# A change to a kernel

A Trainium2 kernel in raw Bass. Each change is traced through the code before it is run; then its result is given, and at the end why.

## The inputs

The reference program's inputs, by name, type and shape:

~~~text
r_dense_features: float32 [2048, 128]
ids: int32 [2048, 26]
tbl_0: float32 [12500, 128]
tbl_1: float32 [1000, 128]
tbl_2: float32 [12500, 128]
tbl_3: float32 [1000, 128]
tbl_4: float32 [125000, 128]
tbl_5: float32 [1000, 128]
tbl_6: float32 [1000, 128]
tbl_7: float32 [1000, 128]
tbl_8: float32 [1000, 128]
tbl_9: float32 [1000, 128]
tbl_10: float32 [12500, 128]
tbl_11: float32 [1000, 128]
tbl_12: float32 [12500, 128]
tbl_13: float32 [1000, 128]
tbl_14: float32 [12500, 128]
tbl_15: float32 [1250, 128]
tbl_16: float32 [1250, 128]
tbl_17: float32 [12500, 128]
tbl_18: float32 [1250, 128]
tbl_19: float32 [1000, 128]
tbl_20: float32 [12500, 128]
tbl_21: float32 [1000, 128]
tbl_22: float32 [12500, 128]
tbl_23: float32 [1250, 128]
tbl_24: float32 [12500, 128]
tbl_25: float32 [1000, 128]
W_top1: float32 [607, 512]
b_top1: float32 [512]
W_top2: float32 [512, 256]
b_top2: float32 [256]
W_top3: float32 [256, 1]
~~~

## The kernel

This version passes the check below. Lines that stand in the diff are not repeated here, as marked.

~~~python
from contextlib import ExitStack
import concourse.bass as bass
from concourse import mybir
F32 = mybir.dt.float32
F32R = mybir.dt.float32r
I32 = mybir.dt.int32
ALU = mybir.AluOpType
ACT = mybir.ActivationFunctionType
P = 128
QUAD = 32
PER = P // QUAD
TILES = 2
BANK = 512
NUM_TABLES = 26
SELECTED = [3, 5, 7, 9, 11, 13, 6, 8]
def runs(features):
    out, i = [], 0
    while i < len(features):
        step = features[i + 1] - features[i] if i + 1 < len(features) else 1
        n = 1
        while i + n < len(features) and features[i + n] - features[i + n - 1] == step:
            n += 1
        out.append((i, features[i], step, n))
        i += n
    return out
def dlrm_kernel(nc: bass.Bass, dense, ids, selected_ids, tables, W1, b1, W2, b2, W3, out):
    B, D = dense.shape
    NT = len(tables)
    F = NT + 1
    H1, H2 = W1.shape[1], W2.shape[1]
    PAIRS = F * (F - 1) // 2
    MACRO = TILES * P
    NM = B // MACRO
    KC = next(k for k in range(1, 9) if PAIRS % k == 0 and PAIRS // k <= P)
    KP = PAIRS // KC
# ... lines 36 to 67 stand in the diff
    Q_H1 = Q_CHUNK + KC
    Q_H2 = Q_H1 + N1
    Q_Y = Q_H2 + N2
    T_USES = Q_Y + 1
    assert T_USES % 2 == 0
    with ExitStack() as ctx:
        def sb(name, shape, dt=F32):
            return ctx.enter_context(nc.sbuf_tensor(name, shape, dt))
        def ps(name, shape):
            return ctx.enter_context(nc.psum_tensor(name, shape, F32))
        def sem(name):
            return ctx.enter_context(nc.semaphore(name))
        ident = sb("ident", [P, P])
        ids_sb = sb("ids_sb", [P, B // P, NT], I32)
        idx = [sb(f"idx{t}", [P, NT], I32) for t in range(TILES)]
        rows = [sb(f"rows{t}", [P, len(gathered_features), D]) for t in range(TILES)]
        x = [sb(f"x{t}", [D, P, QUAD]) for t in range(TILES)]
        dense_new = sb("dense_new", [D, PER, GROUPS])
# ... lines 86 to 111 stand in the diff
        hot = [sb(f"hot{i}", [VK, VC, MACRO], F32R) for i in range(HOTS)]
        picked = sb("picked", [D, NS, MACRO])
        x_ps = [ps(f"x_ps{i}", [P, 4, P]) for i in range(2)]
        gram_ps = [ps(f"gram_ps{i}", [P, UNIT_BANKS, BANK]) for i in range(2)]
        tail_ps = [ps(f"tail_ps{i}", [P, BANK]) for i in range(2)]
        ids_loaded = sem("ids_loaded")
        dense_loaded = [sem(f"dense_loaded{t}") for t in range(TILES)]
        weights_loaded = sem("weights_loaded")
        raw_loaded = [sem(f"raw_loaded{i}") for i in range(RAWS)]
        hi_ready = sem("hi_ready")
        lo_ready = sem("lo_ready")
        ids_all_loaded = [sem(f"ids_all_loaded{h}") for h in range(2)]
        iota_ready = sem("iota_ready")
        rows_ready = sem("rows_ready")
        ident_ready = sem("ident_ready")
        pads_ready = sem("pads_ready")
        w_summed = sem("w_summed")
        w_hi_ready = [sem("w_hi_ready_act"), sem("w_hi_ready_dve")]
# ... lines 130 to 136 stand in the diff
        joined = [sem(f"joined{t}") for t in range(TILES)]
        dense_hi_kept = sem("dense_hi_kept")
        dense_kept = sem("dense_kept")
        pairs_hi_moved = sem("pairs_hi_moved")
        h1_moved = sem("h1_moved")
        h1_split = sem("h1_split")
        gram_filled = sem("gram_filled")
        gram_moved = [sem("gram_moved_act"), sem("gram_moved_dve")]
        tail_begun = sem("tail_begun")
        tail_filled = sem("tail_filled")
        tail_moved = [sem(f"tail_moved{i}") for i in range(2)]
        stored = sem("stored")
        def wait(eng, s, value):
            if not isinstance(value, int) or value > 0:
                eng.wait_ge(s, value)
        block = ctx.enter_context(nc.Block())
        @block.sync
        def _(sp):
# ... lines 155 to 190 stand in the diff
            sp.wait_ge(stored, 16)
        @block.gpsimd
        def _(pool):
            def gather(m, t):
                tile = m * TILES + t
                pool.tensor_copy(idx[t][:], ids_sb[:, tile, :]).then_inc(idx_ready, 1)
# ... lines 197 to 203 stand in the diff
                                out=rows[t][:, i, :], out_offset=None, in_=tables[f - 1],
                                in_offset=bass.IndirectOffsetOnAxis(ap=idx[t][:, f - 1:f], axis=0),
                            ).then_inc(gathered[t][g], 16)
                        i += 1
            pool.iota(row_i[:], pattern=[[1, VC]], base=0, channel_multiplier=VC).then_inc(iota_ready, 1)
            pool.memset(ident[:], 0.0).then_inc(ident_ready, 1)
            pool.wait_ge(ident_ready, 1)
            pool.affine_select(out=ident[:], in_=ident[:], compare_op=ALU.not_equal, fill=1.0, base=0,
                               pattern=[[-1, P]], channel_multiplier=1).then_inc(ident_ready, 1)
            pool.wait_ge(ids_loaded, 16)
            for t in range(TILES):
# ... lines 215 to 221 stand in the diff
            def x_bank(m, k):
# ... lines 223 to 244 stand in the diff
                    for part in (table_hi, table_lo):
                        last = pe.matmul(bank, part[j][:, c, :], hot[j % HOTS][:, c, :],
# ... lines 247 to 285 stand in the diff
                        last = pe.transpose(bank[0:KP, s * GROUPS:(s + 1) * GROUPS],
                                            pairs[:, s, c * KP:(c + 1) * KP], ident[0:GROUPS, 0:GROUPS])
                    last.then_inc(tail_filled, 1)
            def product(bank, operands):
                steps = [(w[a], v[b]) for w, v in operands for a, b in ((0, 0), (0, 1), (1, 0))]
# ... lines 291 to 312 stand in the diff
                for s in range(PER):
                    for c in range(N2):
                        last = pe.matmul(bank[0:GROUPS, s:s + 1], h2[:, c, s * GROUPS:(s + 1) * GROUPS],
# ... lines 316 to 368 stand in the diff
                rows_s = slice(QUAD * s, QUAD * (s + 1))
                src = gram_ps[k % 2][rows_s, :, 0:PER_BANK * SW]
                src = src.rearrange("p b (i s f) -> p b i s f", s=PER, f=F)[:, :, :, s, :]
                dst = gram[rows_s, :, k * UNIT:(k + 1) * UNIT]
                last = copy(dst.rearrange("p f (b i) -> p b i f", b=UNIT_BANKS), src)
            return last
        def pair_columns(copy, q):
            for j, f0 in enumerate(pair_banks[q]):
                for i in range(2):
                    f = f0 + i
                    block_f = tail_ps[q % 2][i * GROUPS:(i + 1) * GROUPS, j * P:(j + 1) * P]
                    n = F - 1 - f
                    last = copy(pairs[:, :, first_pair[f]:first_pair[f] + n],
                                block_f.rearrange("p (s f) -> p s f", f=QUAD)[:, :, f + 1:F])
            return last
        @block.scalar
# ... lines 385 to 393 stand in the diff
                        copy(dense_new[:, :, t * QUAD:(t + 1) * QUAD],
                             x_ps[k % 2][:, 0, :].rearrange("p (g s) -> p s g", s=PER))
                    for i, f, step, n in runs(features):
# ... lines 397 to 405 stand in the diff
            def join(m, t):
                wait(act, gram_filled, (m - 1) * (TILES * UNITS) + (t + 1) * UNITS)
                for i in range(2):
                    act.wait_ge(x_moved[i], x_base(m) // 2)
                for i, f, step, n in runs(selected_features):
# ... lines 411 to 510 stand in the diff
            def copy(dst, src):
                return dve.tensor_copy(dst, src)
            def low_part(lo, whole, hi):
                return dve.tensor_tensor(lo, whole, hi.bitcast(F32), ALU.subtract)
# ... lines 515 to 528 stand in the diff
                    if c % HALF == HALF - 1:
                        last.then_inc(hot_ready, 1)
            def keep_dense(m):
                dve.wait_ge(dense_hi_kept, m + 1)
                low_part(dense_t[1][:], dense_new[:], dense_t[0][:]).then_inc(dense_kept, 1)
# ... lines 534 to 617 stand in the diff
        + ["W_top1", "b_top1", "W_top2", "b_top2", "W_top3"])
def kernel(**inputs):
    import numpy as _np
    import concourse.bacc as _bacc
    from concourse import mybir as _mybir
    from concourse.bass_utils import run_bass_kernel_spmd as _run
    nc = _bacc.Bacc("TRN2", target_bir_lowering=False, num_devices=1)
    given = {name: _np.ascontiguousarray(inputs[name]) for name in _INS}
    given["selected_ids"] = _np.ascontiguousarray(given["ids"].T[SELECTED])
    arrays, aps = {}, {}
    for name, a in given.items():
        arrays[f"in_{name}_dram"] = a
        aps[name] = nc.dram_tensor(f"in_{name}_dram", a.shape, _mybir.dt.from_np(a.dtype), kind="ExternalInput").ap()
    batch = inputs["r_dense_features"].shape[0]
    out = nc.dram_tensor("out_0_dram", (batch, 1), _mybir.dt.float32, kind="ExternalOutput").ap()
    dlrm_kernel(nc, aps["r_dense_features"], aps["ids"], aps["selected_ids"],
                [aps[f"tbl_{f}"] for f in range(NUM_TABLES)],
                aps["W_top1"], aps["b_top1"], aps["W_top2"], aps["b_top2"], aps["W_top3"], out)
    r = _run(nc, [arrays], core_ids=[0])
    return r.results[0]["out_0_dram"]
~~~

## The check

Each version is built for the chip and then run in the instruction-level simulator with its race detector on. The run must end, and the outputs must be finite and agree with the reference within bounds. A version can fail by a data race, a semaphore race, a deadlock, NaN or inf, wrong values, a read of memory that it has not written, or a refusal by the build. The simulator fills memory that was never written with NaN and refuses most reads of bytes that still belong to an earlier tile.

## Change 1, to the kernel above

~~~diff
--- before.py
+++ after.py
@@ -36,32 +36,47 @@
     N1, N2 = H1 // P, H2 // P
     GROUPS = MACRO // PER
     first_pair = [f * F - f * (f + 1) // 2 for f in range(F)]
-    assert D == P and F <= QUAD and MACRO <= BANK
+    assert D == P and F <= QUAD and MACRO <= BANK and (N1, N2) == (4, 2)
     NS = len(SELECTED)
     SROWS = tables[SELECTED[0]].shape[0]
     VC = 8
     VK = SROWS // VC
     assert all(tables[f].shape[0] == SROWS for f in SELECTED) and VK * VC == SROWS and VK <= P
     HALF = VC // 2
+    ID_PARTS = [range(0, (NS + 1) // 2), range((NS + 1) // 2, NS)]
     HOTS = 2
     RAWS = P * QUAD // (VC * D)
-    assert (KC + 2) * H1 + N1 * H2 <= P * QUAD
     PARTS = ("hi", "lo")
     selected_features = [f + 1 for f in SELECTED]
     gathered_features = [f for f in range(F) if f not in selected_features]
-    feature_groups = [gathered_features[i:i + 4] for i in range(0, len(gathered_features), 4)]
-    NG = len(feature_groups)
     assert gathered_features[0] == 0
+    quads = [gathered_features[i:i + 4] for i in range(0, len(gathered_features), 4)]
+    if NS % 2:
+        feature_groups = [quads, quads[:-1] + [quads[-1][:2], quads[-1][2:]]]
+    else:
+        feature_groups = [quads, quads]
     UNIT_BANKS = 2
     PER_BANK = 4
     UNIT = UNIT_BANKS * PER_BANK
     UNITS = P // PER // UNIT
     SW = PER * F
-    EARLY = NS // 2
-    X_USES = TILES * NG + NS
-    assert NS % 2 == 0 and X_USES % 2 == 0
+    def x_order(ahead):
+        def group(t, g0, g1=None):
+            return [("rows", t, g) for g in range(len(feature_groups[t]))[g0:g1]]
+        def table(*js):
+            return [("table", j) for j in js if j < NS and ahead]
+        return (group(0, 0, 2) + table(0) + group(0, 2, 4) + table(1) + group(0, 4) + table(2)
+                + group(1, 0, 4) + table(3) + group(1, 4) + table(4, 5, 6, 7))
+    X_USES = len(x_order(True))
+    assert X_USES % 2 == 0
     def x_base(m):
         return m * X_USES + NS
+    def x_use(m, *step):
+        if isinstance(m, int) and m < 0:
+            return X_USES - NS + step[1]
+        return x_order(not isinstance(m, int) or m < NM - 1).index(step)
+    def x_last(m, t):
+        return x_use(m, "rows", t, len(feature_groups[t]) - 1)
     assert F % 2 == 1 and 2 * GROUPS == P
     pair_banks = [list(range(f, min(f + 8, F - 1), 2)) for f in range(0, F - 1, 8)]
     Q_CHUNK = len(pair_banks)
@@ -86,26 +101,27 @@
         dense_t = [sb(f"dense_t_{part}", [D, PER, GROUPS], F32R) for part in PARTS]
         gram = sb("gram", [P, F, GROUPS])
         pairs = sb("pairs", [GROUPS, PER, PAIRS])
-        pairs_t = [sb(f"pairs_t_{part}", [KP, KC, MACRO], F32R) for part in PARTS]
+        pairs_t = sb("pairs_t", [KP, 2, KC, MACRO], F32R)
         w1d = [sb(f"w1d_{part}", [P, H1], F32R) for part in PARTS]
         w1p = [sb(f"w1p_{part}", [KP, KC, H1], F32R) for part in PARTS]
         w2 = [sb(f"w2_{part}", [P, N1, H2], F32R) for part in PARTS]
         w3 = sb("w3", [P, N2])
         bias1 = sb("bias1", [P, N1])
         bias2 = sb("bias2", [P, N2])
-        h1_new = [sb(f"h1_new{i}", [P, MACRO]) for i in range(2)]
-        h1 = [sb(f"h1_{part}", [P, N1, MACRO], F32R) for part in PARTS]
+        h1_new = sb("h1_new", [P, 2, MACRO])
+        h1 = sb("h1", [P, 2, N1, MACRO], F32R)
         h2 = sb("h2", [P, N2, MACRO])
         y = sb("y", [GROUPS, NM, PER])
         table_hi = [sb(f"table_hi{j}", [VK, VC, D], F32R) for j in range(NS)]
         table_lo = [sb(f"table_lo{j}", [VK, VC, D], F32R) for j in range(NS)]
-        x_flat = [x[t][:].rearrange("d b f -> d (b f)") for t in range(TILES)]
-        table_raw = [x_flat[0][0:VK, i * VC * D:(i + 1) * VC * D].rearrange("k (c d) -> k c d", c=VC)
-                     for i in range(RAWS)]
-        w1p_raw = x_flat[1][0:KP, 0:KC * H1].rearrange("k (c n) -> k c n", c=KC)
-        w1a_raw = x_flat[1][:, KC * H1:(KC + 1) * H1]
-        w1b_raw = x_flat[1][:, (KC + 1) * H1:(KC + 2) * H1]
-        w2_raw = x_flat[1][:, (KC + 2) * H1:(KC + 2) * H1 + N1 * H2].rearrange("p (c n) -> p c n", c=N1)
+        x_flat = x[1][:].rearrange("d b f -> d (b f)")
+        RAW = VC * D
+        table_raw = [x_flat[0:VK, i * RAW:(i + 1) * RAW].rearrange("k (c d) -> k c d", c=VC) for i in range(RAWS)]
+        w2_raw = x_flat[:, 0:N1 * H2].rearrange("p (c n) -> p c n", c=N1)
+        w1p_raw = x_flat[0:KP, RAW:RAW + KC * H1].rearrange("k (c n) -> k c n", c=KC)
+        w1a_raw = h1_new[:].rearrange("p a b -> p (a b)")
+        w1b_raw = h2[:].rearrange("p c b -> p (c b)")
+        assert NS >= RAWS >= 3 and N1 * H2 <= RAW and KC * H1 <= 2 * RAW and 2 * MACRO == H1 == N2 * MACRO
         row_i = sb("row_i", [P, VC], I32)
         row_f = sb("row_f", [P, VC])
         ids_all = sb("ids_all", [P, NS, MACRO], I32)
@@ -130,7 +146,7 @@
         w_lo_ready = sem("w_lo_ready")
         idx_ready = sem("idx_ready")
         gathers_begun = sem("gathers_begun")
-        gathered = [[sem(f"gathered{t}_{g}") for g in range(NG)] for t in range(TILES)]
+        gathered = [[sem(f"gathered{t}_{g}") for g in range(len(feature_groups[t]))] for t in range(TILES)]
         hot_ready = sem("hot_ready")
         x_filled = sem("x_filled")
         x_moved = [sem(f"x_moved{i}") for i in range(2)]
@@ -155,36 +171,41 @@
             def load_dense(m, t):
                 sp.dma_start(rows[t][:, 0, :], dense[bass.ds((m * TILES + t) * P, P), :]).then_inc(dense_loaded[t], 16)
             def load_ids_all(m, h):
-                js = slice(h * NS // 2, (h + 1) * NS // 2)
+                js = slice(ID_PARTS[h][0], ID_PARTS[h][-1] + 1)
                 src = selected_ids[js, bass.ds(m * MACRO, MACRO)]
                 sp.dma_start(ids_all[:, js, :], src.partition_broadcast(P)).then_inc(ids_all_loaded[h], 16)
             sp.dma_start(ids_sb[:], ids.rearrange("(t p) f -> p t f", p=P)).then_inc(ids_loaded, 16)
+            load_ids_all(0, 0)
             for j in range(NS):
                 if j >= RAWS:
                     sp.wait_ge(hi_ready, j - RAWS + 1)
                     sp.wait_ge(lo_ready, j - RAWS + 1)
                 src = tables[SELECTED[j]].rearrange("(k c) d -> k c d", c=VC)
                 sp.dma_start(table_raw[j % RAWS], src).then_inc(raw_loaded[j % RAWS], 16)
-                if j < 2:
-                    load_ids_all(0, j)
-                elif j < 4:
-                    load_dense(0, j - 2)
+                if j == 0:
+                    load_ids_all(0, 1)
+                elif j <= TILES:
+                    load_dense(0, j - 1)
             sp.dma_start(w1a_raw, W1[0:D, :]).then_inc(weights_loaded, 16)
             sp.dma_start(w1b_raw, W1[D + PAIRS:, :]).then_inc(weights_loaded, 16)
-            sp.dma_start(w1p_raw, W1[D:D + PAIRS, :].rearrange("(c k) n -> k c n", k=KP)).then_inc(weights_loaded, 16)
-            sp.dma_start(w2_raw, W2.rearrange("(c p) n -> p c n", p=P)).then_inc(weights_loaded, 16)
             sp.dma_start(w3[:], W3.rearrange("(c p) o -> p (c o)", p=P),
                          allow_slow_non_contiguous=True).then_inc(weights_loaded, 16)
             sp.dma_start(bias1[:], b1.rearrange("(c p) -> p c", p=P),
                          allow_slow_non_contiguous=True).then_inc(weights_loaded, 16)
             sp.dma_start(bias2[:], b2.rearrange("(c p) -> p c", p=P),
                          allow_slow_non_contiguous=True).then_inc(weights_loaded, 16)
+            for n, (raw, src) in enumerate(((w2_raw, W2.rearrange("(c p) n -> p c n", p=P)),
+                                            (w1p_raw, W1[D:D + PAIRS, :].rearrange("(c k) n -> k c n", k=KP)))):
+                taken = max(j for j in range(NS) if j % RAWS in ((0,), (1, 2))[n]) + 1
+                sp.wait_ge(hi_ready, taken)
+                sp.wait_ge(lo_ready, taken)
+                sp.dma_start(raw, src).then_inc(weights_loaded, 16)
             with sp.Fori(1, NM) as m:
                 for h in range(2):
-                    sp.wait_ge(hot_ready, (m - 1) * (2 * NS) + NS * (h + 1))
+                    sp.wait_ge(hot_ready, (m - 1) * (2 * NS) + 2 * (ID_PARTS[h][-1] + 1))
                     load_ids_all(m, h)
                 for t in range(TILES):
-                    sp.wait_ge(x_filled, x_base(m - 1) + (t + 1) * NG + t * EARLY)
+                    sp.wait_ge(x_filled, x_base(m - 1) + x_last(m - 1, t) + 1)
                     load_dense(m, t)
             sp.wait_ge(tail_moved[Q_Y % 2], 1 + T_USES // 2 * NM)
             sp.dma_start(out.rearrange("(m g s) o -> g m (s o)", m=NM, s=PER), y[:]).then_inc(stored, 16)
@@ -197,7 +218,7 @@
                 pool.wait_ge(idx_ready, tile + 1)
                 pool.sem_inc(gathers_begun, 1)
                 i = 0
-                for g, features in enumerate(feature_groups):
+                for g, features in enumerate(feature_groups[t]):
                     for f in features:
                         if f > 0:
                             pool.indirect_dma_start(
@@ -215,7 +236,7 @@
                 gather(0, t)
             with pool.Fori(1, NM) as m:
                 for t in range(TILES):
-                    pool.wait_ge(x_filled, x_base(m - 1) + (t + 1) * NG + t * EARLY)
+                    pool.wait_ge(x_filled, x_base(m - 1) + x_last(m - 1, t) + 1)
                     gather(m, t)
         @block.tensor
         def _(pe):
@@ -223,22 +244,23 @@
                 n = x_base(m) // 2 + k // 2
                 wait(pe, x_moved[k % 2], n)
                 return x_ps[k % 2]
-            def transposes(m, t, k0):
-                i = 0
-                for g, features in enumerate(feature_groups):
+            def transposes(m, t, g0, g1):
+                for g in range(g0, g1):
+                    features = feature_groups[t][g]
                     pe.wait_ge(gathered[t][g], (m + 1) * 16 * sum(f > 0 for f in features))
                     if features[0] == 0:
                         pe.wait_ge(dense_loaded[t], (m + 1) * 16)
-                    bank = x_bank(m, k0 + g)
-                    for j in range(len(features)):
-                        last = pe.transpose(bank[:, j, :], rows[t][:, i, :], ident[:])
-                        i += 1
+                    bank = x_bank(m, x_use(m, "rows", t, g))
+                    for j, f in enumerate(features):
+                        last = pe.transpose(bank[:, j, :], rows[t][:, gathered_features.index(f), :], ident[:])
                     last.then_inc(x_filled, 1)
-            def select(m, j, k):
+            def select(m, j):
+                if j >= NS:
+                    return
                 if isinstance(m, int) and m < 0:
                     pe.wait_ge(hi_ready, j + 1)
                     pe.wait_ge(lo_ready, j + 1)
-                bank = x_bank(m, k)[:].rearrange("p a b -> p (a b)")[:, 0:MACRO]
+                bank = x_bank(m, x_use(m, "table", j))[:].rearrange("p a b -> p (a b)")[:, 0:MACRO]
                 for c in range(VC):
                     if c % HALF == 0:
                         pe.wait_ge(hot_ready, (m + 1) * (2 * NS) + (2 * j + c // HALF + 1))
@@ -247,39 +269,42 @@
                                          start=(c == 0 and part is table_hi),
                                          stop=(c == VC - 1 and part is table_lo))
                 last.then_inc(x_filled, 1)
-            def gram_products(m, t, u0, u1, k_end):
-                if u0 == 0:
+            def gram_products(m, t, u):
+                if u == 0:
+                    if isinstance(m, int) and m == 0:
+                        pe.wait_ge(pads_ready, t + 1)
                     for i in range(2):
-                        pe.wait_ge(x_moved[i], x_base(m) // 2 + (k_end + 1 - i) // 2)
+                        pe.wait_ge(x_moved[i], x_base(m) // 2 + (x_last(m, t) + 2 - i) // 2)
                     pe.wait_ge(joined[t], m + 1)
-                for u in range(u0, u1):
-                    k = t * UNITS + u
-                    for e in range(2):
-                        wait(pe, gram_moved[e], m * (TILES * UNITS) + (k - 1))
-                    for i in range(UNIT):
-                        a = PER * (u * UNIT + i)
-                        last = pe.matmul(
-                            gram_ps[k % 2][:, i // PER_BANK, (i % PER_BANK) * SW:(i % PER_BANK + 1) * SW],
-                            x[t][:, a:a + PER, :], x[t][:, a:a + PER, 0:F], start=True, stop=True)
-                    last.then_inc(gram_filled, 1)
+                k = t * UNITS + u
+                for e in range(2):
+                    wait(pe, gram_moved[e], m * (TILES * UNITS) + (k - 1))
+                for i in range(UNIT):
+                    a = PER * (u * UNIT + i)
+                    last = pe.matmul(
+                        gram_ps[k % 2][:, i // PER_BANK, (i % PER_BANK) * SW:(i % PER_BANK + 1) * SW],
+                        x[t][:, a:a + PER, :], x[t][:, a:a + PER, 0:F], start=True, stop=True)
+                last.then_inc(gram_filled, 1)
             def tail_bank(m, q):
                 pe.wait_ge(tail_moved[q % 2], m * (T_USES // 2) + (q // 2 + 1))
                 return tail_ps[q % 2]
             def tail_ready(m, q):
                 pe.wait_ge(tail_moved[0], m * (T_USES // 2) + ((q + 1) // 2 + 1))
                 pe.wait_ge(tail_moved[1], m * (T_USES // 2) + (q // 2 + 1))
-            def pair_transposes(m):
-                for e in range(2):
-                    pe.wait_ge(gram_moved[e], (m + 1) * (TILES * UNITS))
-                for q, features in enumerate(pair_banks):
+            def pair_transposes(m, q0, q1):
+                if q0 == 0:
+                    for e in range(2):
+                        pe.wait_ge(gram_moved[e], (m + 1) * (TILES * UNITS))
+                for q in range(q0, q1):
                     bank = tail_bank(m, q)
-                    for j, f in enumerate(features):
+                    for j, f in enumerate(pair_banks[q]):
                         last = pe.transpose(bank[:, j * P:(j + 1) * P],
                                             gram[:, f:f + 2, :].rearrange("p f g -> p (f g)"), ident[:])
                     last.then_inc(tail_filled, 1)
-            def chunk_transposes(m):
-                tail_ready(m, Q_CHUNK)
-                for c in range(KC):
+            def chunk_transposes(m, c0, c1):
+                if c0 == 0:
+                    tail_ready(m, Q_CHUNK)
+                for c in range(c0, c1):
                     bank = tail_bank(m, Q_CHUNK + c)
                     pe.sem_inc(tail_begun, 1)
                     for s in range(PER):
@@ -291,22 +316,23 @@
                 for i, (w, v) in enumerate(steps):
                     last = pe.matmul(bank, w, v, start=(i == 0), stop=(i == len(steps) - 1))
                 last.then_inc(tail_filled, 1)
-            def layer1(m, n0, n1):
-                if n0 == 0:
+            def layer1(m, n):
+                if n == 0:
                     tail_ready(m, Q_H1)
                     pe.wait_ge(dense_kept, m + 1)
-                for n in range(n0, n1):
-                    bank = tail_bank(m, Q_H1 + n)[:, 0:MACRO]
-                    cols = slice(n * P, (n + 1) * P)
-                    operands = [([w[:, cols] for w in w1d], [v[:].rearrange("p s g -> p (s g)") for v in dense_t])]
-                    operands += [([w[:, c, cols] for w in w1p], [v[:, c, :] for v in pairs_t]) for c in range(KC)]
-                    product(bank, operands)
-            def layer2(m):
-                pe.wait_ge(h1_split, 1 + (m + 1) * N1)
-                for n in range(N2):
-                    bank = tail_bank(m, Q_H2 + n)[:, 0:MACRO]
-                    cols = slice(n * P, (n + 1) * P)
-                    product(bank, [([w[:, c, cols] for w in w2], [v[:, c, :] for v in h1]) for c in range(N1)])
+                bank = tail_bank(m, Q_H1 + n)[:, 0:MACRO]
+                cols = slice(n * P, (n + 1) * P)
+                operands = [([w[:, cols] for w in w1d], [v[:].rearrange("p s g -> p (s g)") for v in dense_t])]
+                operands += [([w[:, c, cols] for w in w1p], [pairs_t[:, i, c, :] for i in range(2)])
+                             for c in range(KC)]
+                product(bank, operands)
+            def layer2(m, n):
+                if n == 0:
+                    pe.wait_ge(h1_split, 1 + (m + 1) * N1)
+                bank = tail_bank(m, Q_H2 + n)[:, 0:MACRO]
+                cols = slice(n * P, (n + 1) * P)
+                product(bank, [([w[:, c, cols] for w in w2], [h1[:, i, c, :] for i in range(2)])
+                               for c in range(N1)])
             def layer3(m):
                 tail_ready(m, Q_Y)
                 bank = tail_bank(m, Q_Y)
@@ -316,53 +342,67 @@
                                          w3[:, c:c + 1], start=(c == 0), stop=(c == N2 - 1))
                 last.then_inc(tail_filled, 1)
             def macro_tile(m, before, ahead):
-                k1 = NG + (EARLY if ahead else 0)
-                transposes(m, 0, 0)
-                if ahead:
-                    select(m, 0, NG)
-                if before:
-                    pair_transposes(m - 1)
-                gram_products(m, 0, 0, 2, NG)
-                if ahead:
-                    select(m, 1, NG + 1)
-                gram_products(m, 0, 2, 4, NG)
-                if before:
-                    chunk_transposes(m - 1)
-                if ahead:
-                    select(m, 2, NG + 2)
-                if before:
-                    layer1(m - 1, 0, 2)
-                if ahead:
-                    select(m, 3, NG + 3)
-                if before:
-                    layer1(m - 1, 2, 4)
-                transposes(m, 1, k1)
-                if ahead:
-                    select(m, 4, k1 + NG)
-                if before:
-                    layer2(m - 1)
-                gram_products(m, 1, 0, 2, k1 + NG)
-                if ahead:
-                    select(m, 5, k1 + NG + 1)
+                transposes(m, 0, 0, 2)
+                if before:
+                    pair_transposes(m - 1, 0, 2)
+                if ahead:
+                    select(m, 0)
+                transposes(m, 0, 2, 4)
+                if before:
+                    pair_transposes(m - 1, 2, Q_CHUNK)
+                if ahead:
+                    select(m, 1)
+                transposes(m, 0, 4, len(feature_groups[0]))
+                if before:
+                    chunk_transposes(m - 1, 0, 2)
+                if ahead:
+                    select(m, 2)
+                gram_products(m, 0, 0)
+                if before:
+                    chunk_transposes(m - 1, 2, KC)
+                for u in range(1, UNITS):
+                    transposes(m, 1, u - 1, u)
+                    gram_products(m, 0, u)
+                    if before:
+                        layer1(m - 1, u - 1)
+                transposes(m, 1, UNITS - 1, UNITS)
+                if ahead:
+                    select(m, 3)
+                if before:
+                    layer1(m - 1, N1 - 1)
+                transposes(m, 1, UNITS, len(feature_groups[1]))
+                if ahead:
+                    select(m, 4)
+                if before:
+                    layer2(m - 1, 0)
+                gram_products(m, 1, 0)
+                if before:
+                    layer2(m - 1, 1)
+                gram_products(m, 1, 1)
+                if ahead:
+                    select(m, 5)
                 if before:
                     layer3(m - 1)
-                gram_products(m, 1, 2, 4, k1 + NG)
-                if ahead:
-                    for j in range(6, NS):
-                        select(m, j, k1 + NG + j - EARLY)
+                gram_products(m, 1, 2)
+                if ahead:
+                    select(m, 6)
+                gram_products(m, 1, 3)
+                if ahead:
+                    select(m, 7)
             for j in range(NS):
-                select(-1, j, X_USES - NS + j)
+                select(-1, j)
             pe.wait_ge(ident_ready, 2)
-            pe.wait_ge(pads_ready, TILES)
+            macro_tile(0, False, True)
             pe.wait_ge(w_lo_ready, 3)
-            macro_tile(0, False, True)
             with pe.Fori(1, NM - 1) as m:
                 macro_tile(m, True, True)
             macro_tile(NM - 1, True, False)
-            pair_transposes(NM - 1)
-            chunk_transposes(NM - 1)
-            layer1(NM - 1, 0, N1)
-            layer2(NM - 1)
+            pair_transposes(NM - 1, 0, Q_CHUNK)
+            chunk_transposes(NM - 1, 0, KC)
+            for n in range(N1):
+                layer1(NM - 1, n)
+            for n in range(N2):
+                layer2(NM - 1, n)
             layer3(NM - 1)
         def gram_quadrants(copy, e, k):
             for s in (2 * e, 2 * e + 1):
@@ -385,9 +425,10 @@
         def _(act):
             def copy(dst, src):
                 return act.activation(dst, src, ACT.Copy)
-            def transposes(m, t, k0):
-                for g, features in enumerate(feature_groups):
-                    k = k0 + g
+            def transposes(m, t, g0, g1):
+                for g in range(g0, g1):
+                    features = feature_groups[t][g]
+                    k = x_use(m, "rows", t, g)
                     act.wait_ge(x_filled, x_base(m) + (k + 1))
                     if g == 0:
                         wait(act, dense_kept, m)
@@ -397,9 +438,12 @@
                         last = copy(x[t][:, :, f:f + (n - 1) * step + 1:step],
                                     x_ps[k % 2][:, i:i + n, :].rearrange("p f b -> p b f"))
                     last.then_inc(x_moved[k % 2], 1)
-            def select(m, j, k):
+            def select(m, j):
+                if j >= NS:
+                    return
                 if not (isinstance(m, int) and m < 0):
                     act.wait_ge(joined[1], m + 1)
+                k = x_use(m, "table", j)
                 act.wait_ge(x_filled, x_base(m) + (k + 1))
                 src = x_ps[k % 2][:].rearrange("p a b -> p (a b)")[:, 0:MACRO]
                 copy(picked[:, j, :], src).then_inc(x_moved[k % 2], 1)
@@ -411,100 +455,113 @@
                     last = copy(x[t][:, :, f:f + (n - 1) * step + 1:step],
                                 picked[:, i:i + n, t * P:(t + 1) * P].rearrange("p f b -> p b f"))
                 last.then_inc(joined[t], 1)
-            def keep_dense(m, moved):
-                for i in range(2):
-                    act.wait_ge(x_moved[i], moved)
+            def keep_dense(m):
+                for t in range(TILES):
+                    k = x_use(m, "rows", t, 0)
+                    act.wait_ge(x_moved[k % 2], x_base(m) // 2 + (k // 2 + 1))
                 copy(dense_t[0][:], dense_new[:]).then_inc(dense_hi_kept, 1)
-            def gram_products(m, t, u0, u1):
-                for k in range(t * UNITS + u0, t * UNITS + u1):
-                    act.wait_ge(gram_filled, m * (TILES * UNITS) + (k + 1))
-                    gram_quadrants(copy, 0, k).then_inc(gram_moved[0], 1)
-            def pair_transposes(m):
-                for q in range(0, Q_CHUNK, 2):
-                    act.wait_ge(tail_filled, m * T_USES + (q + 1))
-                    pair_columns(copy, q).then_inc(tail_moved[0], 1)
-            def chunk_transposes(m):
-                for c in range(KC):
+            def gram_products(m, t, u):
+                k = t * UNITS + u
+                act.wait_ge(gram_filled, m * (TILES * UNITS) + (k + 1))
+                gram_quadrants(copy, 0, k).then_inc(gram_moved[0], 1)
+            def pair_transposes(m, q):
+                act.wait_ge(tail_filled, m * T_USES + (q + 1))
+                pair_columns(copy, q).then_inc(tail_moved[0], 1)
+            def chunk_transposes(m, c0, c1):
+                for c in range(c0, c1):
                     q = Q_CHUNK + c
                     act.wait_ge(tail_filled, m * T_USES + (q + 1))
-                    copy(pairs_t[0][:, c, :], tail_ps[q % 2][0:KP, 0:MACRO]).then_inc(pairs_hi_moved, 1)
-            def layer1(m, n0, n1):
-                for n in range(n0, n1):
-                    q = Q_H1 + n
-                    act.wait_ge(tail_filled, m * T_USES + (q + 1))
-                    act.wait_ge(h1_split, m * N1 + n)
-                    src = tail_ps[q % 2][:, 0:MACRO]
-                    act.activation(h1_new[n % 2][:], src, ACT.Relu, bias=bias1[:, n:n + 1]).then_inc(h1_moved, 1)
-                    act.activation(h1[0][:, n, :], src, ACT.Relu,
-                                   bias=bias1[:, n:n + 1]).then_inc(tail_moved[q % 2], 1)
-            def layer2(m):
-                for n in range(N2):
-                    q = Q_H2 + n
-                    act.wait_ge(tail_filled, m * T_USES + (q + 1))
-                    act.activation(h2[:, n, :], tail_ps[q % 2][:, 0:MACRO], ACT.Relu,
-                                   bias=bias2[:, n:n + 1]).then_inc(tail_moved[q % 2], 1)
+                    copy(pairs_t[:, 0, c, :], tail_ps[q % 2][0:KP, 0:MACRO]).then_inc(pairs_hi_moved, 1)
+            def layer1(m, n):
+                q = Q_H1 + n
+                act.wait_ge(tail_filled, m * T_USES + (q + 1))
+                act.wait_ge(h1_split, m * N1 + n)
+                src = tail_ps[q % 2][:, 0:MACRO]
+                act.activation(h1_new[:, n % 2, :], src, ACT.Relu, bias=bias1[:, n:n + 1]).then_inc(h1_moved, 1)
+                act.activation(h1[:, 0, n, :], src, ACT.Relu, bias=bias1[:, n:n + 1]).then_inc(tail_moved[q % 2], 1)
+            def layer2(m, n):
+                q = Q_H2 + n
+                act.wait_ge(tail_filled, m * T_USES + (q + 1))
+                act.activation(h2[:, n, :], tail_ps[q % 2][:, 0:MACRO], ACT.Relu,
+                               bias=bias2[:, n:n + 1]).then_inc(tail_moved[q % 2], 1)
             def layer3(m):
                 act.wait_ge(tail_filled, m * T_USES + (Q_Y + 1))
                 copy(y[:, m, :], tail_ps[Q_Y % 2][0:GROUPS, 0:PER]).then_inc(tail_moved[Q_Y % 2], 1)
             def macro_tile(m, before, ahead):
-                k1 = NG + (EARLY if ahead else 0)
-                if before:
-                    keep_dense(m - 1, x_base(m) // 2)
+                transposes(m, 0, 0, 2)
+                if before:
+                    pair_transposes(m - 1, 0)
                 join(m, 0)
-                transposes(m, 0, 0)
+                if not before:
+                    act.wait_ge(lo_ready, NS)
+                    act.wait_ge(w_lo_ready, 3)
                 join(m, 1)
                 if ahead:
-                    select(m, 0, NG)
-                if before:
-                    pair_transposes(m - 1)
-                gram_products(m, 0, 0, 2)
-                if ahead:
-                    select(m, 1, NG + 1)
-                gram_products(m, 0, 2, 4)
-                if before:
-                    chunk_transposes(m - 1)
-                if ahead:
-                    select(m, 2, NG + 2)
-                if before:
-                    layer1(m - 1, 0, 2)
-                if ahead:
-                    select(m, 3, NG + 3)
-                if before:
-                    layer1(m - 1, 2, 4)
-                transposes(m, 1, k1)
-                if ahead:
-                    select(m, 4, k1 + NG)
-                if before:
-                    layer2(m - 1)
-                gram_products(m, 1, 0, 2)
-                if ahead:
-                    select(m, 5, k1 + NG + 1)
+                    select(m, 0)
+                transposes(m, 0, 2, 4)
+                if before:
+                    pair_transposes(m - 1, 2)
+                if ahead:
+                    select(m, 1)
+                transposes(m, 0, 4, len(feature_groups[0]))
+                if before:
+                    chunk_transposes(m - 1, 0, 2)
+                if ahead:
+                    select(m, 2)
+                gram_products(m, 0, 0)
+                if before:
+                    chunk_transposes(m - 1, 2, KC)
+                for u in range(1, UNITS):
+                    transposes(m, 1, u - 1, u)
+                    gram_products(m, 0, u)
+                    if before:
+                        layer1(m - 1, u - 1)
+                transposes(m, 1, UNITS - 1, UNITS)
+                if ahead:
+                    select(m, 3)
+                if before:
+                    layer1(m - 1, N1 - 1)
+                keep_dense(m)
+                transposes(m, 1, UNITS, len(feature_groups[1]))
+                if ahead:
+                    select(m, 4)
+                if before:
+                    layer2(m - 1, 0)
+                gram_products(m, 1, 0)
+                if before:
+                    layer2(m - 1, 1)
+                gram_products(m, 1, 1)
+                if ahead:
+                    select(m, 5)
                 if before:
                     layer3(m - 1)
-                gram_products(m, 1, 2, 4)
-                if ahead:
-                    for j in range(6, NS):
-                        select(m, j, k1 + NG + j - EARLY)
+                gram_products(m, 1, 2)
+                if ahead:
+                    select(m, 6)
+                gram_products(m, 1, 3)
+                if ahead:
+                    select(m, 7)
             act.nop().then_inc(tail_moved[0], 1)
             for j in range(NS):
                 act.wait_ge(raw_loaded[j % RAWS], 16 * (j // RAWS + 1))
                 copy(table_hi[j][:], table_raw[j % RAWS]).then_inc(hi_ready, 1)
                 if j > 0:
-                    select(-1, j - 1, X_USES - NS + j - 1)
+                    select(-1, j - 1)
+            select(-1, NS - 1)
             act.wait_ge(weights_loaded, 16 * 7)
             copy(w1p[0][:], w1p_raw)
             copy(w2[0][:], w2_raw).then_inc(w_hi_ready[0], 1)
-            select(-1, NS - 1, X_USES - 1)
-            act.wait_ge(pads_ready, TILES)
             macro_tile(0, False, True)
             with act.Fori(1, NM - 1) as m:
                 macro_tile(m, True, True)
             macro_tile(NM - 1, True, False)
-            keep_dense(NM - 1, x_base(NM - 1) // 2 + NG)
-            pair_transposes(NM - 1)
-            chunk_transposes(NM - 1)
-            layer1(NM - 1, 0, N1)
-            layer2(NM - 1)
+            for q in range(0, Q_CHUNK, 2):
+                pair_transposes(NM - 1, q)
+            chunk_transposes(NM - 1, 0, KC)
+            for n in range(N1):
+                layer1(NM - 1, n)
+            for n in range(N2):
+                layer2(NM - 1, n)
             layer3(NM - 1)
         @block.vector
         def _(dve):
@@ -515,14 +572,16 @@
             def selected(m, j):
                 if isinstance(m, int) and m == 0:
                     return j + 1
-                return x_base(m - 1) + (NG + j if j < EARLY else 2 * NG + j) + 1
+                return x_base(m - 1) + (x_use(m - 1, "table", j) + 1)
             def build_hot(m, j, c0=0, c1=VC):
+                if j >= NS:
+                    return
                 if c0 == 0:
-                    dve.wait_ge(ids_all_loaded[j // (NS // 2)], (m + 1) * 16)
+                    dve.wait_ge(ids_all_loaded[0 if j in ID_PARTS[0] else 1], (m + 1) * 16)
                     if j >= HOTS:
                         dve.wait_ge(x_filled, selected(m, j - HOTS))
                     elif not (isinstance(m, int) and m == 0):
-                        dve.wait_ge(x_filled, selected(m - 1, j - HOTS + NS))
+                        dve.wait_ge(x_filled, selected(m - 1, NS - HOTS + j))
                 for c in range(c0, c1):
                     last = dve.tensor_scalar(hot[j % HOTS][:, c, :], ids_all[0:VK, j, :],
                                              row_f[0:VK, c:c + 1], None, ALU.is_equal)
@@ -534,84 +593,90 @@
             def gram_products(m, k):
                 dve.wait_ge(gram_filled, m * (TILES * UNITS) + (k + 1))
                 gram_quadrants(copy, 1, k).then_inc(gram_moved[1], 1)
-            def pair_transposes(m):
-                for q in range(1, Q_CHUNK, 2):
-                    dve.wait_ge(tail_filled, m * T_USES + (q + 1))
-                    pair_columns(copy, q).then_inc(tail_moved[1], 1)
-            def chunk_transposes(m):
-                for c in range(KC):
+            def pair_transposes(m, q):
+                dve.wait_ge(tail_filled, m * T_USES + (q + 1))
+                pair_columns(copy, q).then_inc(tail_moved[1], 1)
+            def chunk_transposes(m, c0, c1):
+                for c in range(c0, c1):
                     q = Q_CHUNK + c
                     dve.wait_ge(pairs_hi_moved, m * KC + (c + 1))
-                    low_part(pairs_t[1][:, c, :], tail_ps[q % 2][0:KP, 0:MACRO],
-                             pairs_t[0][:, c, :]).then_inc(tail_moved[q % 2], 1)
+                    low_part(pairs_t[:, 1, c, :], tail_ps[q % 2][0:KP, 0:MACRO],
+                             pairs_t[:, 0, c, :]).then_inc(tail_moved[q % 2], 1)
             def layer1(m, n):
                 dve.wait_ge(h1_moved, m * N1 + (n + 1))
                 dve.wait_ge(tail_moved[(Q_H1 + n) % 2], m * (T_USES // 2) + ((Q_H1 + n) // 2 + 2))
-                low_part(h1[1][:, n, :], h1_new[n % 2][:], h1[0][:, n, :]).then_inc(h1_split, 1)
+                low_part(h1[:, 1, n, :], h1_new[:, n % 2, :], h1[:, 0, n, :]).then_inc(h1_split, 1)
             def macro_tile(m, before, ahead):
                 hots = build_hot if ahead else lambda *a: None
-                if before:
-                    keep_dense(m - 1)
+                if not before:
+                    split_weights()
                 hots(m + 1, 0)
+                if before:
+                    pair_transposes(m - 1, 1)
                 hots(m + 1, 1)
                 if before:
-                    pair_transposes(m - 1)
+                    pair_transposes(m - 1, 3)
+                hots(m + 1, 2, 0, HALF)
+                if before:
+                    chunk_transposes(m - 1, 0, 2)
+                hots(m + 1, 2, HALF, VC)
                 gram_products(m, 0)
+                if before:
+                    chunk_transposes(m - 1, 2, KC)
                 gram_products(m, 1)
-                hots(m + 1, 2, 0, HALF)
+                if before:
+                    layer1(m - 1, 0)
+                hots(m + 1, 3, 0, HALF)
                 gram_products(m, 2)
-                hots(m + 1, 2, HALF, VC)
+                if before:
+                    layer1(m - 1, 1)
+                hots(m + 1, 3, HALF, VC)
                 gram_products(m, 3)
                 if before:
-                    chunk_transposes(m - 1)
-                hots(m + 1, 3, 0, HALF)
-                if before:
-                    layer1(m - 1, 0)
-                hots(m + 1, 3, HALF, VC)
-                if before:
-                    layer1(m - 1, 1)
+                    layer1(m - 1, 2)
                 hots(m + 1, 4)
                 if before:
-                    layer1(m - 1, 2)
                     layer1(m - 1, 3)
-                hots(m + 1, 5)
+                keep_dense(m)
+                hots(m + 1, 5, 0, HALF)
                 gram_products(m, UNITS)
+                hots(m + 1, 5, HALF, VC)
                 hots(m + 1, 6, 0, HALF)
                 gram_products(m, UNITS + 1)
                 hots(m + 1, 6, HALF, VC)
                 gram_products(m, UNITS + 2)
-                hots(m + 1, 7, 0, HALF)
+                hots(m + 1, 7)
                 gram_products(m, UNITS + 3)
-                hots(m + 1, 7, HALF, VC)
+            def split_weights():
+                dve.wait_ge(weights_loaded, 16 * 7)
+                dve.tensor_tensor(w1a_raw, w1a_raw, w1b_raw, ALU.add).then_inc(w_summed, 1)
+                dve.wait_ge(w_summed, 1)
+                copy(w1d[0][:], w1a_raw).then_inc(w_hi_ready[1], 1)
+                dve.wait_ge(w_hi_ready[0], 1)
+                low_part(w1p[1][:], w1p_raw, w1p[0][:]).then_inc(w_lo_ready, 1)
+                low_part(w2[1][:], w2_raw, w2[0][:]).then_inc(w_lo_ready, 1)
+                dve.wait_ge(w_hi_ready[1], 1)
+                low_part(w1d[1][:], w1a_raw, w1d[0][:]).then_inc(w_lo_ready, 1)
+                dve.wait_ge(lo_ready, NS)
+                dve.wait_ge(w_lo_ready, 3)
+                dve.memset(x[1][:, :, F:QUAD], 0.0).then_inc(pads_ready, 1)
             dve.nop().then_inc(tail_moved[1], 1)
             dve.nop().then_inc(h1_split, 1)
+            dve.memset(x[0][:, :, F:QUAD], 0.0).then_inc(pads_ready, 1)
             dve.wait_ge(iota_ready, 1)
             copy(row_f[:], row_i[:]).then_inc(rows_ready, 1)
             dve.wait_ge(rows_ready, 1)
             for j in range(NS):
+                build_hot(0, j)
                 dve.wait_ge(hi_ready, j + 1)
                 low_part(table_lo[j][:], table_raw[j % RAWS], table_hi[j][:]).then_inc(lo_ready, 1)
-                build_hot(0, j)
-            dve.wait_ge(weights_loaded, 16 * 7)
-            dve.tensor_tensor(w1a_raw, w1a_raw, w1b_raw, ALU.add).then_inc(w_summed, 1)
-            dve.wait_ge(w_summed, 1)
-            copy(w1d[0][:], w1a_raw).then_inc(w_hi_ready[1], 1)
-            dve.wait_ge(w_hi_ready[0], 1)
-            low_part(w1p[1][:], w1p_raw, w1p[0][:]).then_inc(w_lo_ready, 1)
-            low_part(w2[1][:], w2_raw, w2[0][:]).then_inc(w_lo_ready, 1)
-            dve.wait_ge(w_hi_ready[1], 1)
-            low_part(w1d[1][:], w1a_raw, w1d[0][:]).then_inc(w_lo_ready, 1)
-            dve.wait_ge(lo_ready, NS)
-            dve.wait_ge(w_lo_ready, 3)
-            for t in range(TILES):
-                dve.memset(x[t][:, :, F:QUAD], 0.0).then_inc(pads_ready, 1)
             macro_tile(0, False, True)
             with dve.Fori(1, NM - 1) as m:
                 macro_tile(m, True, True)
             macro_tile(NM - 1, True, False)
-            keep_dense(NM - 1)
-            pair_transposes(NM - 1)
-            chunk_transposes(NM - 1)
+            for q in range(1, Q_CHUNK, 2):
+                pair_transposes(NM - 1, q)
+            chunk_transposes(NM - 1, 0, KC)
             for n in range(N1):
                 layer1(NM - 1, n)
 _INS = (["r_dense_features", "ids"] + [f"tbl_{f}" for f in range(NUM_TABLES)]
~~~

### Trace

1. The diff in order.
 - Setup: adds `ID_PARTS`, per-tile `feature_groups`, `x_order`, `x_use` and `x_last`; drops `NG` and `EARLY`.
 - Buffers: `pairs_t`, `h1` and `h1_new` are merged. Raw staging moves: tables into `x[1]`, with `w2_raw`, `w1p_raw` at other offsets in it; `w1a_raw` into `h1_new`; `w1b_raw` into `h2`.
 - sync: DMA order, waits before the two weight loads, new `hot_ready` and `x_filled` thresholds.
 - gpsimd: gather threshold.
 - tensor: finer pieces interleaved, `pads_ready` wait moved, `w_lo_ready` wait after macro 0.
 - scalar: `join(m, 0)` later, `keep_dense(m)` inside its own macro tile, weight copies after the selects.
 - vector: `split_weights` inside macro 0, hot builds before low parts, pads split.

2. Constants. F = 27, PAIRS = 351, so KC = 3 and KP = 117. MACRO = 256, H1 = 512, H2 = 256, UNITS = 4, RAWS = 4. Gathered features number 19, giving five groups per tile. X_USES = 10 + 8 = 18. The new assert holds: 1024 <= 1024, 1536 <= 2048, 512 == 512 == 512. The merged tensors have the same bytes as before, so space does not grow.

3. Does `x_order` match the issue order? Indices: tile 0 groups at 0, 1, 3, 4, 6; tables 0, 1, 2 at 2, 5, 7; tile 1 groups 0..3 at 8..11; table 3 at 12; group 4 at 13; tables 4..7 at 14..17. The PE's `macro_tile` issues T0(0,1), S0, T0(2,3), S1, T0(4), S2, three T1 in the `u` loop, T1(3), S3, T1(4), S4, S5, S6, S7. It agrees, and scalar has the same order. In the last macro tile, indices are 0..9. For m = -1, `x_use` gives 10 + j and `x_base(-1)` = -10, so the use number is j. `x_bank` then waits j // 2 in the prologue.

4. Gram's bank wait: `(x_last(m, t) + 2 - i) // 2`. With x_last = 6, this asks 4 even and 3 odd uses; indices 0, 2, 4, 6 and 1, 3, 5 give exactly those. With 13 it asks 7 and 7. In the last macro, 4 asks 3 and 2. Correct.

5. Staging. `w2_raw` is slot 0, `w1p_raw` slots 1 and 2. `taken` is 5 (table 4) and 7 (table 6), and both `hi_ready` and `lo_ready` are awaited, so both readers of the slots are done. All seven weight DMAs are counted at 112 before any use, a full count as the Trainium skill's DMA page asks.

6. Does x[1] get overwritten while raw data is live? Scalar waits `lo_ready, NS` and `w_lo_ready, 3` before `join(m, 1)`; its own raw reads precede `w_hi_ready[0]`, which vector awaited. Vector's pad memset of x[1] follows the same two waits. x[0] holds no raw data now, so early `transposes(0, 0, 0, 2)` is free. The two pad increments come from vector in order, and PE waits `t + 1`, covering 1 for x[0] and 2 for x[1]. All 32 columns are written before gram reads them.

7. `h1_new` and `h2` as staging: their first normal writes are `layer1(0, ·)` and `layer2(0, ·)` on scalar, behind `tail_filled` from PE work issued after `pe.wait_ge(w_lo_ready, 3)`. The third increment follows the last read of `w1a_raw`; the sum that reads `w1b_raw` is behind `w_summed`. Ordered.

8. Scalar's `transposes(m, 0, 0, 2)` now precedes `join(m, 0)`. Is x[0] still read by gram of m-1? Scalar already waited `gram_filled` to m*8 in `gram_products(m - 1, 1, 3)`. Closed. `picked` is overwritten only after `joined[1]` reaches m+1.

9. `keep_dense(m)` overwrites `dense_t` in macro m. Layer 1 of m-1 reads it; scalar has passed `layer1(m - 1, N1 - 1)`, whose `tail_filled` wait proves those matmuls done, the TensorE page stating that MATMULs complete in program order. Vector's low half waits `dense_hi_kept`. Its data: rows group 0 of tile 1 is index 8, wait x_moved[0] >= base + 5 (0, 2, 4, 6, 8); in the last macro index 5, x_moved[1] >= base + 3. The next `dense_new` write waits `dense_kept >= m`. PE awaits m+1 for layer 1. The removed epilogue calls are covered, as `keep_dense(m)` runs in every macro tile.

10. Gram and pairs. `gram` is rewritten only after `gram_filled` of G0, issued after `pair_transposes(m - 1, 2, Q_CHUNK)`. `pairs` is rewritten after tail_filled of the next macro, later than all chunks on PE. Tail uses: Q_CHUNK = 4, Q_H1 = 7, Q_H2 = 11, Q_Y = 13, T_USES = 14. `tail_ready(4)` asks 3 and 3: one nop plus q0, q2 and q1, q3. `tail_ready(13)` asks 8 and 7: seven even and six odd plus the nop. Chunk banks are freed by vector after scalar's `pairs_hi_moved`. The printed pieces keep q ascending on every engine.

11. Deadlock in the prologue. Vector: hot 0, low 0, hot 1, low 1, hot 2 awaiting x_filled >= 1, which needs only hi, lo and hot of table 0. In general hot j needs select j-2, which needs low j-2, already issued. Select 2 needs scalar's move of use 0, which follows hi 1. SP's reload of table 4 needs hi and lo of table 0. No cycle. Scalar reaches the weight copies after select 7, and vector awaits them only in `split_weights`. PE's S0 of macro 0 waits for vector after that; scalar's copies precede its own macro tile.

12. Deadlock in a middle macro. Vector: hot0, q1, hot1, q3, hot2a, C0, C1, hot2b, G0, C2, G1, L0, hot3a, G2, L1, hot3b, G3, L2, hot4, L3, keep. PE's S0 needs hot0; hot1 needs the old S7; q3 follows S0 and needs q1; S1 needs hot1; hot2a needs S0; C0, C1 precede S2, which needs hot2b; G0 and C2 follow. S3 needs hot3b, behind L1, issued by PE earlier. S4 needs hot4, behind L2 and G3, both earlier on PE. L2 work needs all h1 splits, before which vector waits on nothing later. S5 needs hot5b, behind G4; S6 needs hot6b, behind G5; S7 needs hot7, behind G6 and S5. Every edge points backwards in PE order.

13. Ids and rows. `hot_ready` thresholds are 8 and 16 per macro, the same values as before. `ids_all_loaded` halves are tables 0..3 and 4..7, matching the `ID_PARTS` test. `hots(m+1, 0)` waits S6 of m-1 via `selected(m - 1, NS - HOTS + j)`; at build m = 1 that gives 7. Rows are refilled after x_last + 1 = 7 or 14, past each tile's last transpose; `gathered_features.index(f)` equals gather's running `i`.

14. Operands: `pairs_t[:, 0, c, :]` and `h1[:, 0, n, :]` are single-run slices with partition in dim 0, legal for both writers and PE. The low part reads PSUM plus one SBUF input, within the one-PSUM-input rule of the Trainium skill's PSUM page. No engine waits on `tail_begun`, and its increments per chunk are unchanged.

15. No fault survives. The riskiest new access is table and weight staging in `x[1]` against the join and pads, closed by `act.wait_ge(w_lo_ready, 3)` with `lo_ready, NS`. The forecast is a pass.

Verdict before the run: it passes the check (chance of passing: 88 in 100).

### Result

The version passed the check.

## Why change 1 passed

A near version failed with a data race:

~~~text
RaceCondition: Single-core race (core 0)
WRITE(x1) without proper synchronization with prior op READ(x1) which is Activation instruction #17, but this WRITE is only synchronized with Activation instructions through #16.
Prior Instruction I-1863 : ACT Activation wait:S[weights_loaded]>=112 out=[dt.float32r@w1p_hi_set:[[1536, 117], [1, 1536]]] in=[dt.float32@x1_set+1024:[[4096, 117], [1, 1536]], 0, 1, 0] func=ActivationFunctionType.Copy 
Current Instruction I-1877 : ACT Activation wait:S[x_moved1]>=4 out=[dt.float32@x1_set+4:[[4096, 128], [32, 128], [2, 6]]] in=[dt.float32@picked_set+128:[[2048, 128], [1, 128], [256, 6]], 0, 1, 0] func=ActivationFunctionType.Copy 
~~~

From that version to this one:

~~~diff
--- before.py
+++ after.py
@@ -493,4 +493,7 @@
                     pair_transposes(m - 1, 0)
                 join(m, 0)
+                if not before:
+                    act.wait_ge(lo_ready, NS)
+                    act.wait_ge(w_lo_ready, 3)
                 join(m, 1)
                 if ahead:
@@ -509,7 +512,4 @@
                 if before:
                     chunk_transposes(m - 1, 2, KC)
-                else:
-                    act.wait_ge(lo_ready, NS)
-                    act.wait_ge(w_lo_ready, 3)
                 for u in range(1, UNITS):
                     transposes(m, 1, u - 1, u)
@@ -609,4 +609,6 @@
             def macro_tile(m, before, ahead):
                 hots = build_hot if ahead else lambda *a: None
+                if not before:
+                    split_weights()
                 hots(m + 1, 0)
                 if before:
@@ -618,6 +620,4 @@
                 if before:
                     chunk_transposes(m - 1, 0, 2)
-                else:
-                    split_weights()
                 hots(m + 1, 2, HALF, VC)
                 gram_products(m, 0)
~~~

The weak spot is `x[1]` in macro tile 0. It stages raw tables, `w2_raw` and `w1p_raw`, and `join(0, 1)` then writes features into it. That join's own waits do not cover the staging: for m = 0 its `gram_filled` threshold is 0, and the `x_moved` waits ask only 4.

`act.wait_ge(lo_ready, NS)` and `act.wait_ge(w_lo_ready, 3)` now stand before `join(m, 1)`. The first covers all eight table splits. The second covers the weight splits, and vector begins those only after `dve.wait_ge(w_hi_ready[0], 1)`, which scalar raises on its `w2[0]` copy, after the `w1p[0]` copy.

The near version had these two waits in the `else` branch beside `chunk_transposes(m - 1, 2, KC)`, behind the join. Its message names the pair. I-1863 reads 1536 elements per partition at `x1_set+1024` (`w1p_raw`, RAW = 1024) on ACT. I-1877 writes `x1_set+4`, stride 2, 6 features, from `picked_set+128`: `join(0, 1)`, holding only `x_moved1]>=4`. The rule is the message's: between two Activation instructions a write needs synchronization with the prior read of those bytes even on one engine, and this one reached only #16, not #17. Vector's later `low_part(w1p[1][:], w1p_raw, ...)` was likewise unguarded there; the message does not name that pair.

The trace in hindsight. The forecast was right. Step 6 decided it: it named both scalar waits before `join(m, 1)` and the chain through `w_hi_ready[0]`, and step 15 ranked that place riskiest. The near version's message confirms the ranking.

No step that carries the verdict is false. Step 14's remark that the low part reads PSUM plus one SBUF input holds for `pairs_t` only; the low part of `h1` reads `h1_new` and `h1`, both in SBUF, which the one-PSUM-input rule also allows. The recounted numbers hold: 18 uses per macro tile (10 in the last), `taken` 5 and 7, gram waits 4 and 3, then 7 and 7, tail waits 3 and 3, then 8 and 7.

The pass settles, for the simulator, the prologue and middle-tile orders of steps 11 and 12. It settles nothing about the chip.

To carry over. When staging data moves into a buffer that later holds features, check that the first feature write comes after waits covering every reader of the staging, including earlier reads by the writing engine itself.
